# A change to a kernel

A Trainium2 kernel in Tile for eight cores. Each change is traced through the code before it is run; then its result is given, and at the end why.

## The reference

~~~python
import numpy as np
import jax
import jax.numpy as jnp
def _softmax(x, axis=-1):
    return jax.nn.softmax(x, axis=axis)
def _gelu(x):
    return jax.nn.gelu(x, approximate=True)
def _silu(x):
    return jax.nn.silu(x)
def _sigmoid(x):
    return jax.nn.sigmoid(x)
def _layernorm(x, axis=-1, eps=1e-05):
    m = jnp.mean(x, axis=axis, keepdims=True)
    v = jnp.var(x, axis=axis, keepdims=True)
    return (x - m) / jnp.sqrt(v + eps)
def _scatter_add(tgt, idx, src, axis=0):
    return tgt.at[idx].add(src)
def _segment_sum(src, seg, n):
    return jax.ops.segment_sum(src, seg, n)
kernel_name = 'mk_seq_postln_d1_jaxref_r8_7c0e26'
def setup_float32(seed: int=0):
    np.random.seed(seed)
    _w = jnp.asarray
    def _L0_attn_setup():
        import jax, jax.numpy as jnp
        import numpy as np
        B, T, D = (1, 256, 512)
        H, G = (32, 8)
        HD = D // H
        REP = H // G
        KV_DIM = 2 * HD * G
        key = jax.random.key(0)
        k0, k1, k2, k3 = jax.random.split(key, 4)
        x = jax.random.normal(k0, (B, T, D), dtype=jnp.float32)
        Wq = jax.random.normal(k1, (D, D), dtype=jnp.float32) * 0.02
        Wkv = jax.random.normal(k2, (D, KV_DIM), dtype=jnp.float32) * 0.02
        Wo = jax.random.normal(k3, (D, D), dtype=jnp.float32) * 0.02
        bo = jnp.zeros((D,), dtype=jnp.float32)
        return {'x': x, 'Wq': Wq, 'Wkv': Wkv, 'Wo': Wo, 'bo': bo}
    _L0_attn_in = _L0_attn_setup()
    def _L0_ffn_setup():
        import jax, jax.numpy as jnp
        import numpy as np
        B_, S, D_IN, D_OUT = (4, 256, 512, 512)
        N, RANK, ALPHA = (8, 16, 32)
        SCALE = ALPHA / RANK
        key = jax.random.key(0)
        kx, ka, kb, kw, kbias = jax.random.split(key, 5)
        x = jax.random.normal(kx, (B_, S, D_IN), dtype=jnp.float32)
        lora_A = jax.random.normal(ka, (N, RANK, D_IN), dtype=jnp.float32) * (1.0 / np.sqrt(D_IN))
        lora_B = jax.random.normal(kb, (N, D_OUT, RANK), dtype=jnp.float32) * (1.0 / np.sqrt(RANK))
        W = jax.random.normal(kw, (D_OUT, D_IN), dtype=jnp.float32) * (1.0 / np.sqrt(D_IN))
        bias = jax.random.normal(kbias, (D_OUT,), dtype=jnp.float32) * 0.01
        lora_weights = jnp.full((N,), 1.0 / N, dtype=jnp.float32)
        return {'x': x, 'lora_A': lora_A, 'lora_B': lora_B, 'W': W, 'bias': bias, 'lora_weights': lora_weights}
    _L0_ffn_in = _L0_ffn_setup()
    _d = {'L0_attn_x': _L0_attn_in['x'], 'L0_attn_Wq': _L0_attn_in['Wq'], 'L0_attn_Wkv': _L0_attn_in['Wkv'], 'L0_attn_Wo': _L0_attn_in['Wo'], 'L0_attn_bo': _L0_attn_in['bo'], 'L0_ffn_lora_A': _L0_ffn_in['lora_A'], 'L0_ffn_lora_B': _L0_ffn_in['lora_B'], 'L0_ffn_W': _L0_ffn_in['W'], 'L0_ffn_bias': _L0_ffn_in['bias'], 'L0_ffn_lora_weights': _L0_ffn_in['lora_weights']}
    _x0 = _d['L0_attn_x']
    _d['L0_attn_x'] = jax.random.normal(jax.random.fold_in(jax.random.key(0), 1), (1, 1024, 512), dtype=_x0.dtype)
    del _x0
    return _d
def reference_float32(L0_attn_x, L0_attn_Wq, L0_attn_Wkv, L0_attn_Wo, L0_attn_bo, L0_ffn_lora_A, L0_ffn_lora_B, L0_ffn_W, L0_ffn_bias, L0_ffn_lora_weights):
    def _L0_attn_ref(x, Wq, Wkv, Wo, bo):
        import jax, jax.numpy as jnp
        import numpy as np
        B, T, D = (1, 256, 512)
        H, G = (32, 8)
        HD = D // H
        REP = H // G
        KV_DIM = 2 * HD * G
        b, t, d = x.shape
        q = jnp.dot(x, Wq).reshape(b, t, H, HD).transpose(0, 2, 1, 3)
        kv = jnp.dot(x, Wkv).reshape(b, t, G, 2, HD).transpose(2, 3, 0, 1, 4)
        k, v = (kv[:, 0], kv[:, 1])
        k = jnp.broadcast_to(k[:, :, None], (G, b, REP, t, HD)).reshape(b, H, t, HD)
        v = jnp.broadcast_to(v[:, :, None], (G, b, REP, t, HD)).reshape(b, H, t, HD)
        scores = jnp.einsum('bhqd,bhkd->bhqk', q, k)
        causal = jnp.triu(jnp.ones((t, t), dtype=bool), 1)
        scores = jnp.where(causal[None, None], -jnp.inf, scores)
        weights = jax.nn.softmax(scores * (1.0 / HD ** 0.5), axis=-1)
        ctx = jnp.einsum('bhqk,bhkd->bhqd', weights, v)
        ctx = ctx.transpose(0, 2, 1, 3).reshape(b, t, d)
        return jnp.dot(ctx, Wo) + bo
    def _L0_ffn_ref(x, lora_A, lora_B, W, bias, lora_weights):
        import jax, jax.numpy as jnp
        import numpy as np
        B_, S, D_IN, D_OUT = (4, 256, 512, 512)
        N, RANK, ALPHA = (8, 16, 32)
        SCALE = ALPHA / RANK
        h = jnp.einsum('bsd,nrd->nbsr', x, lora_A)
        coef = (SCALE * lora_weights)[:, None, None]
        lora_out = jnp.einsum('nbsr,nor->bso', h, lora_B * coef)
        base = jnp.einsum('bsd,od->bso', x, W) + bias
        return base + lora_out
    x = L0_attn_x
    x = _layernorm(x + _L0_attn_ref(x, L0_attn_Wq, L0_attn_Wkv, L0_attn_Wo, L0_attn_bo), axis=-1)
    x = _layernorm(x + _L0_ffn_ref(x, L0_ffn_lora_A, L0_ffn_lora_B, L0_ffn_W, L0_ffn_bias, L0_ffn_lora_weights), axis=-1)
    return x
_drawn_inputs = setup_float32
def setup_float32(seed=0):
    import zlib
    import numpy as np
    out = dict(_drawn_inputs(seed))
    spreads = {'L0_attn_bo': (0.0, 0.1), 'L0_ffn_lora_weights': (0.125, 0.2)}
    factors = {'L0_attn_Wq': 8.0, 'L0_attn_Wkv': 3.362, 'L0_attn_Wo': 3.759, 'L0_ffn_bias': 8.0}
    for name, (base, spread) in spreads.items():
        noise = np.random.default_rng([zlib.crc32(name.encode()), seed]).standard_normal(out[name].shape)
        drawn = base * np.exp(spread * noise) if base else spread * noise
        out[name] = jnp.asarray(drawn.astype(out[name].dtype))
    for name, factor in factors.items():
        out[name] = (out[name] * factor).astype(out[name].dtype)
    return out
def setup_inputs():
    return {k: jnp.asarray(v).astype(jnp.bfloat16) for k, v in setup_float32(0).items()}
def reference(**inputs):
    out = reference_float32(**{k: v.astype(jnp.float32) for k, v in inputs.items()})
    return jax.tree.map(lambda v: v.astype(jnp.bfloat16), out)
~~~

## The kernel

This version passes the check below.

~~~python
import contextlib
import numpy as np
import ml_dtypes
import concourse.bass as bass
import concourse.tile as tile
from concourse import mybir
from concourse.libnrt import PhysicalAddress, get_dma_mask_from_physical, logical_to_physical_core_id
BF = mybir.dt.bfloat16
F32 = mybir.dt.float32
U32 = mybir.dt.uint32
ACT = mybir.ActivationFunctionType
ALU = mybir.AluOpType
ENG = mybir.EngineType
AX = mybir.AxisListType
EPS = 1e-5
def input_shard_spec():
    return {}
def kernel(tc, ins, outs):
    nc = tc.nc
    x = ins["L0_attn_x"]
    wq, wkv, wo, bo = ins["L0_attn_Wq"], ins["L0_attn_Wkv"], ins["L0_attn_Wo"], ins["L0_attn_bo"]
    la, lb, w, bias, lw = (ins["L0_ffn_lora_A"], ins["L0_ffn_lora_B"], ins["L0_ffn_W"],
                           ins["L0_ffn_bias"], ins["L0_ffn_lora_weights"])
    out = outs[0]
    k_, i_ = np.arange(128)[:, None], np.arange(16)[None, :]
    tab_np = np.zeros((8, 128, 18), np.float32)
    for c in range(8):
        tab_np[c, :, :16] = k_ <= 8 * i_ + c
        tab_np[c, :, 16] = (np.arange(128) // 16) % 2 == 0
        tab_np[c, :, 17] = (np.arange(128) // 16) % 2 == 1
    tab_d = nc.inline_tensor(tab_np.astype(ml_dtypes.bfloat16), name="tab")
    with (
        tc.sbuf_pool(name="const", bufs=1) as cp,
        tc.sbuf_pool(name="xr", bufs=3) as xp,
        tc.sbuf_pool(name="pp", bufs=4) as pp,
        tc.sbuf_pool(name="wk", bufs=2) as wk,
        tc.psum_pool(name="pS", bufs=1) as pS,
        tc.psum_pool(name="pacc", bufs=1) as pacc,
        tc.psum_pool(name="pj", bufs=2) as pj,
        contextlib.ExitStack() as stack,
        tc.manual_schedule(engines={ENG.PE, ENG.Activation, ENG.DVE, ENG.Pool, ENG.SP}),
    ):
        xs = cp.tile([128, 512], BF, name="xs")
        tab = cp.tile([128, 18], BF, name="tab")
        wq_s = cp.tile([128, 4, 512], BF, name="wq_s")
        wkv_s = cp.tile([128, 4, 256], BF, name="wkv_s")
        xa = cp.tile([128, 8, 512], BF, name="xa")
        wo_s = cp.tile([128, 4, 512], BF, name="wo_s")
        w_s = cp.tile([128, 4, 512], BF, name="w_s")
        la_s = cp.tile([128, 512], BF, name="la_s")
        lb_s = cp.tile([128, 4, 8, 16], BF, name="lb_s")
        lw_s = cp.tile([128, 8], BF, name="lw_s")
        bo_s = cp.tile([1, 512], BF, name="bo_s")
        bias_s = cp.tile([1, 512], BF, name="bias_s")
        xr = x[0].rearrange("(kb p) d -> p kb d", p=128)
        xi = x[0].rearrange("(i c) d -> i c d", c=8)
        nc.scalar.dma_start(out=wq_s[:], in_=wq.rearrange("(kt p) n -> p kt n", p=128))
        nc.scalar.dma_start(out=xa[:, 0, :], in_=xr[:, 0, :])
        nc.scalar.preload_act_table_set("natural_log_exp_and_others")
        pid = nc.sync.partition_id()
        nc.sync.dma_start(out=xs[:].unsqueeze(1), in_=xi[:, bass.ds(pid, 1), :])
        nc.sync.dma_start(out=wkv_s[:], in_=wkv.rearrange("(kt p) n -> p kt n", p=128))
        nc.sync.dma_start(out=tab[:].unsqueeze(1), in_=tab_d.rearrange("c k i -> k c i")[:, bass.ds(pid, 1), :])
        nc.sync.dma_start(out=xa[:, 1, :], in_=xr[:, 1, :])
        nc.sync.dma_start(out=xa[:, 2:4, :], in_=xr[:, 2:4, :])
        nc.sync.dma_start(out=xa[:, 4:8, :], in_=xr[:, 4:8, :])
        nc.sync.dma_start(out=w_s[:], in_=w.rearrange("(kt p) n -> p kt n", p=128))
        wo_v = wo.rearrange("(g r d) n -> r g d n", g=8, r=4)
        for r in range(4):
            nc.sync.dma_start(out=wo_s[:, r, :], in_=wo_v[r])
        nc.sync.dma_start(out=la_s[:], in_=la.rearrange("n r d -> (n r) d"))
        nc.sync.dma_start(out=lw_s[:], in_=lw[:].unsqueeze(0).to_broadcast([128, 8]))
        for ob in range(4):
            nc.sync.dma_start(out=lb_s[:, ob], in_=lb.rearrange("n (ob o) r -> o ob n r", o=128)[:, ob])
        nc.sync.dma_start(out=bo_s[:], in_=bo[:].unsqueeze(0))
        nc.sync.dma_start(out=bias_s[:], in_=bias[:].unsqueeze(0))
        zero = cp.tile([128, 512], BF, name="zero")
        ones = cp.tile([128, 2, 32], BF, name="ones")
        vp = cp.tile([128, 8, 8, 32], BF, name="vp")
        row1 = cp.tile([1, 128], BF, name="row1")
        epst = cp.tile([128, 1], F32, name="epst")
        ocol = cp.tile([128, 2], BF, name="ocol")
        ident = cp.tile([128, 128], BF, name="ident")
        every = [cp.tile([64, 7, 512], BF, name=f"every{h}") for h in range(2)]
        nc.vector.memset(zero[:], 0.0)
        nc.vector.memset(ones[:], 0.0)
        nc.vector.memset(ones[:, 0, 0:16], 1.0)
        nc.vector.memset(ones[:, 1, 16:32], 1.0)
        nc.vector.memset(vp[:].rearrange("p a b c -> p (a b c)").bitcast(U32), 0)
        nc.gpsimd.memset(ident[:], 1.0)
        nc.gpsimd.affine_select(out=ident[:], in_=ident[:], compare_op=ALU.is_equal, fill=0.0, base=0,
                                pattern=[[-1, 128]], channel_multiplier=1)
        nc.vector.memset(row1[:], 1.0)
        nc.vector.memset(epst[:], EPS)
        nc.vector.memset(ocol[:, 0:1], 1.0 / 512)
        nc.vector.memset(ocol[:, 1:2], -1.0 / 512)
        for h in range(2):
            nc.gpsimd.memset(every[h][:].rearrange("p a b -> p (a b)").bitcast(U32), 0)
        S = pS.tile([128, 4, 2, 256], F32, name="S")
        acc = [pacc.tile([128, 2, 4, 64], F32, name=f"acc{h}") for h in range(2)]
        def warm(k):
            for _ in range(k):
                nc.tensor.matmul(S[:, 3], lhsT=zero[:, 0:128], rhs=zero[:], start=True, stop=True)
        warm(8)
        xTs = {}
        def transpose_block(key, src, evac):
            ps = pj.tile([128, 4, 128], BF, name="tp", tag="pj")
            for t in range(4):
                nc.tensor.transpose(ps[:, t, :], src[:, 128 * t : 128 * t + 128], ident[:])
            dst = cp.tile([128, 4, 128], BF, name="xsT") if key == "own" else xp.tile([128, 4, 128], BF, name="xT")
            evac(dst[:], ps[:])
            xTs[key] = dst
        def dve_copy(o, i):
            nc.vector.tensor_copy(o, i)
        def act_copy(o, i):
            nc.scalar.copy(o, i)
        kT = cp.tile([128, 8, 128], BF, name="kT")
        wqr = cp.tile([128, 4, 4, 128], BF, name="wqr")
        wkc = cp.tile([128, 4, 128], BF, name="wkc")
        evod = cp.tile([128, 2], F32, name="evod")
        qT = [cp.tile([128, 4, 128], BF, name=f"qT{p}") for p in range(2)]
        wk_v = wkv_s[:].rearrange("p kt (g two d) -> p kt two g d", g=8, two=2)
        def project_T(kb):
            transpose_block(kb, xa[:, kb, :], dve_copy)
        def project_KV(kb):
            ps = pj.tile([128, 2, 128], F32, name="kvps", tag="pj")
            vps = ps[:, 1, :].rearrange("p (j e d) -> p j e d", j=4, e=2)
            for t in range(4):
                nc.tensor.matmul(ps[:, 0, :], lhsT=wkc[:, t, :], rhs=xTs[kb][:, t, :], start=(t == 0), stop=(t == 3),
                                 skip_group_check=True)
            for t in range(4):
                nc.tensor.matmul(vps, lhsT=xTs[kb][:, t, :], rhs=wk_v[:, t, 1], start=False, stop=(t == 3),
                                 skip_group_check=True)
            nc.vector.tensor_copy(kT[:, kb, :], ps[:, 0, :])
            nc.vector.tensor_copy(vp[:, kb].rearrange("p (j e) (h d) -> p j (e h) d", e=2, h=2)[:, :, 0::3, :], vps)
        def project_Q(h):
            hs = slice(64 * h, 64 * h + 64)
            qps = pj.tile([128, 4, 64], F32, name="qps", tag="pj")
            for r in range(4):
                for t in range(4):
                    nc.tensor.matmul(qps[:, r, :], lhsT=wqr[:, t, r, :], rhs=xTs["own"][:, t, hs],
                                     start=(t == 0), stop=(t == 3))
            if h == 0:
                nc.scalar.activation(qT[0][:, :, hs], qps[:], ACT.Copy, scale=evod[:, 0:1])
            else:
                nc.vector.tensor_scalar(qT[0][:, :, hs], qps[:], evod[:, 0:1], None, op0=ALU.mult)
            nc.vector.tensor_scalar(qT[1][:, :, hs], qps[:], evod[:, 1:2], None, op0=ALU.mult)
        batches = [(0, kb, e) for kb in range(4) for e in range(2)] + [(1, kb, e) for kb in range(8) for e in range(2)]
        P_of = {}
        def cut(n):
            h, kb, e = batches[n]
            lo = max(0, 16 * kb - 64 * h)
            return h, kb, e, lo, 64 - lo
        def scores(n):
            h, kb, e, lo, wi = cut(n)
            for j in range(4):
                nc.tensor.matmul(S[:, j, n % 2, 0 : 4 * wi].rearrange("p (r i) -> p r i", r=4),
                                 lhsT=kT[32 * j : 32 * j + 32, kb, :],
                                 rhs=qT[e][32 * j : 32 * j + 32, :, 64 * h + lo : 64 * h + 64], start=True, stop=True)
        def exps(n):
            h, kb, e, lo, wi = cut(n)
            P = P_of[n] = pp.tile([128, 4, 256], BF, name="P")
            nc.scalar.activation(P[:, :, 0 : 4 * wi], S[:, :, n % 2, 0 : 4 * wi], ACT.Exp, scale=0.25)
        def masks(n):
            h, kb, e, lo, wi = cut(n)
            if kb // 4 == h:
                P = P_of[n][:, :, 0 : 4 * wi].rearrange("p j (r i) -> p j r i", r=4)[:, :, :, 0:16]
                nc.vector.tensor_tensor(P, P, tab[:, 0:16].unsqueeze(1).unsqueeze(1).to_broadcast([128, 4, 4, 16]),
                                        op=ALU.mult)
        def weigh(n):
            h, kb, e, lo, wi = cut(n)
            P = P_of[n][:, :, 0 : 4 * wi].rearrange("p j (r i) -> p j r i", r=4)
            for a in range(2):
                for j in range(4):
                    nc.tensor.matmul(acc[h][32 * j : 32 * j + 32, a, :, lo:64],
                                     lhsT=vp[:, kb, 2 * j + e, :] if a == 0 else ones[:, e, :], rhs=P[:, j],
                                     start=(kb == 0 and e == 0 and a == 0), stop=(kb == 4 * h + 3 and e == 1),
                                     skip_group_check=True)
        lw2 = cp.tile([128, 8], F32, name="lw2")
        lbs = cp.tile([128, 4, 128], BF, name="lbs")
        bsT = cp.tile([128, 512], BF, name="bsT")
        w2 = cp.tile([128, 4, 512], BF, name="w2")
        wsum = cp.tile([128, 4], F32, name="wsum")
        woc = cp.tile([128, 4, 512], BF, name="woc")
        bsum = cp.tile([1, 1], F32, name="bsum")
        boc = cp.tile([1, 512], BF, name="boc")
        nmr = cp.tile([1, 2, 128], BF, name="nmr")
        scr = cp.tile([128, 4, 256], F32, name="scr")
        def pool_weights():
            half = 256
            src = wo_s[:]
            while half:
                nc.gpsimd.tensor_tensor(scr[:, :, 0:half], src[:, :, 0:half], src[:, :, half : 2 * half], op=ALU.add)
                src = scr[:]
                half //= 2
            nc.gpsimd.tensor_scalar(wsum[:], scr[:, :, 0], 1.0 / 512, None, op0=ALU.mult)
            nc.gpsimd.tensor_scalar(lw2[:], lw_s[:], 2.0, None, op0=ALU.mult)
            for ob in range(4):
                nc.gpsimd.tensor_tensor(lbs[:, ob].rearrange("p (n r) -> p n r", n=8), lb_s[:, ob],
                                        lw2[:].unsqueeze(2).to_broadcast([128, 8, 16]), op=ALU.mult)
        def center_bo():
            nc.vector.tensor_scalar(boc[:], bo_s[:], 1.0 / 512, 0.0, op0=ALU.mult, op1=ALU.add, accum_out=bsum[:])
            nc.vector.tensor_scalar(boc[:], bo_s[:], bsum[:], None, op0=ALU.subtract)
        def center_wo(r):
            nc.vector.tensor_scalar(woc[:, r, :], wo_s[:, r, :], wsum[:, r : r + 1], None, op0=ALU.subtract)
        def lora_T():
            bps = pj.tile([128, 4, 128], BF, name="bps", tag="pj")
            for ob in range(4):
                nc.tensor.transpose(bps[:, ob, :], lbs[:, ob, :], ident[:])
            nc.vector.tensor_copy(bsT[:], bps[:].rearrange("p a b -> p (a b)"))
        def ffn_weight(t):
            wps = pj.tile([128, 512], F32, name="wps", tag="pj")
            nc.tensor.matmul(wps[:], lhsT=la_s[:, 128 * t : 128 * t + 128], rhs=bsT[:], start=True, stop=False,
                             skip_group_check=True)
            for ob in range(4):
                nc.tensor.matmul(wps[:, 128 * ob : 128 * ob + 128], lhsT=w_s[:, ob, 128 * t : 128 * t + 128],
                                 rhs=ident[:], start=False, stop=False, skip_group_check=True)
            nc.tensor.matmul(wps[:, 128 * t : 128 * t + 128], lhsT=ident[:], rhs=ident[:], start=False, stop=True,
                             skip_group_check=True)
            nc.vector.tensor_copy(w2[:, t, :], wps[:])
        def own_mean():
            mps = pj.tile([1, 128], F32, name="mps", tag="pj")
            for t in range(4):
                nc.tensor.matmul(mps[:], lhsT=ocol[:, 1:2], rhs=xTs["own"][:, t, :], start=(t == 0), stop=(t == 3))
            nc.vector.tensor_copy(nmr[:, 0, :], mps[:])
            nc.vector.tensor_tensor(nmr[:, 1, :], mps[:], nmr[:, 0, :], op=ALU.subtract)
        T = [dict(), dict()]
        def normalise(h):
            lnl = wk.tile([128, 256], F32, name="lnl")
            rec = wk.tile([128, 256], F32, name="rec")
            ctxT = T[h]["ctxT"] = wk.tile([128, 4, 64], BF, name="ctxT")
            nc.scalar.activation(lnl[:], acc[h][:, 1].rearrange("p r i -> p (r i)"), ACT.Ln)
            nc.scalar.activation(rec[:], lnl[:], ACT.Exp, scale=-1.0)
            nc.vector.tensor_tensor(ctxT[:], acc[h][:, 0], rec[:].rearrange("p (r i) -> p r i", r=4), op=ALU.mult)
        def y_start(h):
            hs = slice(64 * h, 64 * h + 64)
            yp = T[h]["yp"] = pj.tile([128, 512], F32, name="yp", tag="pj")
            for t in range(4):
                o = yp[:, 64 * t : 64 * t + 64]
                nc.tensor.matmul(o, lhsT=ident[:], rhs=xTs["own"][:, t, hs], start=(t == 0), stop=False, skip_group_check=True)
                nc.tensor.matmul(o, lhsT=boc[:, 128 * t : 128 * t + 128], rhs=row1[:, 0:64], start=False, stop=False,
                                 skip_group_check=True)
                for a in range(2):
                    nc.tensor.matmul(o, lhsT=row1[:], rhs=nmr[:, a, hs], start=False, stop=False, skip_group_check=True)
        def y_finish(h):
            yp, ctxT = T[h]["yp"], T[h]["ctxT"]
            for t in range(4):
                for r in range(4):
                    nc.tensor.matmul(yp[:, 64 * t : 64 * t + 64], lhsT=woc[:, r, 128 * t : 128 * t + 128], rhs=ctxT[:, r, :],
                                     start=False, stop=(r == 3), skip_group_check=True)
            yT = T[h]["yT"] = wk.tile([128, 256], BF, name="yT")
            sq = T[h]["sq"] = wk.tile([128, 256], BF, name="sq")
            nc.vector.tensor_copy(yT[:], yp[:, 0:256])
            if h == 0:
                nc.gpsimd.tensor_tensor(sq[:], yT[:], yT[:], op=ALU.mult)
            else:
                nc.scalar.activation(sq[:], yp[:, 0:256], ACT.Square)
        def ffn(h):
            yp, yT, sq = T[h]["yp"], T[h]["yT"], T[h]["sq"]
            z = T[h]["z"] = pj.tile([64, 512], F32, name="z", tag="pj")
            lnr = wk.tile([1, 64], F32, name="lnr")
            stdr = wk.tile([1, 64], BF, name="stdr")
            eps2 = T[h]["eps2"] = wk.tile([64, 1], F32, name="eps2")
            for t in range(2):
                nc.tensor.matmul(z[:], lhsT=yT[:, 64 * t : 64 * t + 64], rhs=w2[:, t, :], start=(t == 0), stop=False,
                                 skip_group_check=True)
            for t in range(4):
                nc.tensor.matmul(yp[0:1, 256:320], lhsT=ocol[:, 0:1], rhs=sq[:, 64 * t : 64 * t + 64], start=(t == 0),
                                 stop=(t == 3), skip_group_check=True)
            for t in range(4):
                nc.tensor.matmul(yp[0:64, 320:321], lhsT=sq[:, 64 * t : 64 * t + 64], rhs=ocol[:, 0:1], start=(t == 0),
                                 stop=(t == 3), skip_group_check=True)
            nc.scalar.activation(lnr[:], yp[0:1, 256:320], ACT.Ln, bias=epst[0:1])
            nc.scalar.activation(stdr[:], lnr[:], ACT.Exp, scale=0.5)
            nc.vector.tensor_scalar(eps2[:], yp[0:64, 320:321], EPS, EPS, op0=ALU.add, op1=ALU.mult)
            for t in range(2, 4):
                nc.tensor.matmul(z[:], lhsT=yT[:, 64 * t : 64 * t + 64], rhs=w2[:, t, :], start=False, stop=False,
                                 skip_group_check=True)
            nc.tensor.matmul(z[:], lhsT=stdr[:], rhs=bias_s[:], start=False, stop=True, skip_group_check=True)
        def final_stats(h):
            z = T[h]["z"]
            st2 = wk.tile([64, 6], F32, name="st2")
            mv2 = T[h]["mv2"] = wk.tile([64, 2], F32, name="mv2")
            nc.vector.bn_stats(st2[:], z[:])
            nc.vector.bn_aggr(mv2[:], st2[:])
        def final(h):
            z, mv2 = T[h]["z"], T[h]["mv2"]
            lnv = wk.tile([64, 1], F32, name="lnv")
            rs2 = wk.tile([64, 1], F32, name="rs2")
            mine = T[h]["mine"] = cp.tile([64, 512], BF, name=f"mine{h}")
            nc.scalar.activation(lnv[:], mv2[:, 1:2], ACT.Ln, bias=T[h]["eps2"][:])
            nc.scalar.activation(rs2[:], lnv[:], ACT.Exp, scale=-0.5)
            if h == 0:
                nc.vector.tensor_scalar(mine[:], z[:], mv2[:, 0:1], rs2[:], op0=ALU.subtract, op1=ALU.mult)
            else:
                nmr2 = wk.tile([64, 1], F32, name="nmr2")
                nc.vector.tensor_scalar(nmr2[:], mv2[:, 0:1], rs2[:], -1.0, op0=ALU.mult, op1=ALU.mult)
                nc.scalar.activation(mine[:, 256:512], z[:, 256:512], ACT.Identity, scale=rs2[:], bias=nmr2[:])
                nc.vector.tensor_scalar(mine[:, 0:256], z[:, 0:256], mv2[:, 0:1], rs2[:], op0=ALU.subtract, op1=ALU.mult)
        ov = out[0].rearrange("(h i c) d -> h i c d", h=2, c=8)
        def send(h, cc):
            mine, got, recv = T[h]["mine"], every[h], cc.sems[h]
            for arm in tc.SwitchCoreId([ENG.Pool]):
                rank = arm.logical % 8
                base = arm.logical - rank
                def route(r):
                    src = logical_to_physical_core_id(base + r, arm.node_id_4)
                    dst = logical_to_physical_core_id(base, arm.node_id_4)
                    return PhysicalAddress.from_phys(dst, node_id=arm.pa.node_id), get_dma_mask_from_physical(src, dst)
                if rank == 0:
                    cc.wait_entry_barrier(synchronizes=[every[0][:], every[1][:]])
                    cc.wait_inc(recv, sum(route(r)[1].bit_count() for r in range(1, 8)), acquire=[got[:]])
                else:
                    to, mask = route(rank)
                    cc.remote_dma(got[:, rank - 1, :], mine[:], remote_sem=recv, pid=to.pnc,
                                  routing_id=to.rid, dma_engine_mask=mask)
            nc.sync.dma_start(out=ov[h, :, 0, :], in_=mine[:])
            nc.sync.dma_start(out=ov[h, :, 1:8, :], in_=got[:])
        wq_v = wq_s[:].rearrange("p kt (g r d) -> p kt r g d", g=8, r=4)
        for r in range(4):
            nc.vector.tensor_copy(wqr[:, :, r].rearrange("p kt (g d) -> p kt g d", g=8), wq_v[:, :, r])
        project_T(0)
        transpose_block("own", xs, act_copy)
        nc.vector.tensor_copy(wkc[:].rearrange("p kt (g d) -> p kt g d", g=8), wk_v[:, :, 0])
        nc.vector.tensor_copy(evod[:], tab[:, 16:18])
        warm(4)
        project_Q(0)
        project_KV(0)
        warm(5)
        scores(0)
        scores(1)
        project_T(1)
        pool_weights()
        hooks = {
            0: [lambda: project_KV(1)],
            1: [lambda: project_T(2)],
            2: [lambda: project_KV(2), lambda: project_T(3)],
            4: [lambda: project_KV(3)],
            5: [lambda: project_Q(1)],
            6: [lambda: project_T(4)],
            7: [lambda: project_KV(4), lambda: project_T(5)],
            8: [lambda: lora_T(), lambda: own_mean(), lambda: center_bo()],
            9: [lambda: project_KV(5), lambda: center_wo(0), lambda: center_wo(1)],
            10: [lambda: ffn_weight(0), lambda: normalise(0), lambda: center_wo(2), lambda: center_wo(3)],
            11: [lambda: ffn_weight(1)],
            12: [lambda: ffn_weight(2), lambda: y_start(0), lambda: y_finish(0)],
            13: [lambda: ffn_weight(3), lambda: project_T(6)],
            14: [lambda: ffn(0)],
            15: [lambda: project_KV(6), lambda: project_T(7), lambda: final_stats(0)],
            16: [lambda: final(0)],
            17: [lambda: project_KV(7)],
            18: [lambda: send(0, cc)],
        }
        cc = stack.enter_context(
            tc.collective(replica_groups=[list(range(8))], shared_outs=[every[0][:], every[1][:]], sems=2))
        N = len(batches)
        for n in range(N):
            exps(n)
            if 1 <= n < N - 1:
                scores(n + 1)
            if n >= 1:
                masks(n - 1)
            for f in hooks.get(n, []):
                f()
            if n >= 1:
                weigh(n - 1)
        masks(N - 1)
        y_start(1)
        weigh(N - 1)
        normalise(1)
        y_finish(1)
        ffn(1)
        final_stats(1)
        final(1)
        send(1, cc)
~~~

## The check

Each version is built for the chip and then run in the instruction-level simulator with its race detector on. The run must end, and the outputs must be finite and agree with the reference within bounds. A version can fail by a data race, a semaphore race, a deadlock, NaN or inf, wrong values, a read of memory that it has not written, or a refusal by the build. The simulator fills memory that was never written with NaN and refuses most reads of bytes that still belong to an earlier tile. Tile gives a tile its slot at its first write; tiles of one tag take their slots in the order in which the code first writes them, while other ready work may be reordered; a deadlock over slots is found when the kernel is built. The race detector takes semaphore waits and drains, with what follows from them, as order. Queue order serves between TensorE's matmuls and transposes, except in the row-tile case below; on another engine it does not order a compute instruction's write after an earlier compute instruction's read, whatever the distance. It also counts as data races, when nothing orders them, two engines on one PSUM bank and 32-partition quadrant, reads included; two matmuls from different row tiles of one tiling mode into one bank and quadrant; and two Pool instructions in which different Q7 cores both read or both write the same 16 partitions, the cores being counted from each operand's start partition. A wait on an engine's compute instruction covers its earlier compute instructions. Most reads of SBUF or PSUM bytes last written under another tensor's name are refused, padding included.

## Change 1, to the kernel above

~~~diff
--- before.py
+++ after.py
@@ -29,6 +29,12 @@
         tab_np[c, :, 16] = (np.arange(128) // 16) % 2 == 0
         tab_np[c, :, 17] = (np.arange(128) // 16) % 2 == 1
     tab_d = nc.inline_tensor(tab_np.astype(ml_dtypes.bfloat16), name="tab")
+    sel_np = np.zeros((128, 2, 2, 128), np.float32)
+    for p in range(128):
+        j, e, d = p // 32, p // 16 % 2, p % 16
+        sel_np[32 * j + d, 0, e, p] = 1
+        sel_np[32 * j + 16 + d, 1, e, p] = 1
+    sel_d = nc.inline_tensor(sel_np.reshape(128, 512).astype(ml_dtypes.bfloat16), name="sel")
     with (
         tc.sbuf_pool(name="const", bufs=1) as cp,
         tc.sbuf_pool(name="xr", bufs=3) as xp,
@@ -36,7 +42,7 @@
         tc.sbuf_pool(name="wk", bufs=2) as wk,
         tc.psum_pool(name="pS", bufs=1) as pS,
         tc.psum_pool(name="pacc", bufs=1) as pacc,
-        tc.psum_pool(name="pj", bufs=2) as pj,
+        tc.psum_pool(name="pj", bufs=1) as pj,
         contextlib.ExitStack() as stack,
         tc.manual_schedule(engines={ENG.PE, ENG.Activation, ENG.DVE, ENG.Pool, ENG.SP}),
     ):
@@ -64,29 +70,26 @@
         nc.sync.dma_start(out=xa[:, 1, :], in_=xr[:, 1, :])
         nc.sync.dma_start(out=xa[:, 2:4, :], in_=xr[:, 2:4, :])
         nc.sync.dma_start(out=xa[:, 4:8, :], in_=xr[:, 4:8, :])
+        for ob in range(4):
+            nc.sync.dma_start(out=lb_s[:, ob], in_=lb.rearrange("n (ob o) r -> o ob n r", o=128)[:, ob])
+        nc.sync.dma_start(out=lw_s[:], in_=lw[:].unsqueeze(0).to_broadcast([128, 8]))
+        nc.sync.dma_start(out=la_s[:], in_=la.rearrange("n r d -> (n r) d"))
         nc.sync.dma_start(out=w_s[:], in_=w.rearrange("(kt p) n -> p kt n", p=128))
         wo_v = wo.rearrange("(g r d) n -> r g d n", g=8, r=4)
         for r in range(4):
             nc.sync.dma_start(out=wo_s[:, r, :], in_=wo_v[r])
-        nc.sync.dma_start(out=la_s[:], in_=la.rearrange("n r d -> (n r) d"))
-        nc.sync.dma_start(out=lw_s[:], in_=lw[:].unsqueeze(0).to_broadcast([128, 8]))
-        for ob in range(4):
-            nc.sync.dma_start(out=lb_s[:, ob], in_=lb.rearrange("n (ob o) r -> o ob n r", o=128)[:, ob])
         nc.sync.dma_start(out=bo_s[:], in_=bo[:].unsqueeze(0))
         nc.sync.dma_start(out=bias_s[:], in_=bias[:].unsqueeze(0))
         zero = cp.tile([128, 512], BF, name="zero")
-        ones = cp.tile([128, 2, 32], BF, name="ones")
         vp = cp.tile([128, 8, 8, 32], BF, name="vp")
         row1 = cp.tile([1, 128], BF, name="row1")
         epst = cp.tile([128, 1], F32, name="epst")
         ocol = cp.tile([128, 2], BF, name="ocol")
         ident = cp.tile([128, 128], BF, name="ident")
+        sel = cp.tile([128, 2, 2, 128], BF, name="sel")
         every = [cp.tile([64, 7, 512], BF, name=f"every{h}") for h in range(2)]
         nc.vector.memset(zero[:], 0.0)
-        nc.vector.memset(ones[:], 0.0)
-        nc.vector.memset(ones[:, 0, 0:16], 1.0)
-        nc.vector.memset(ones[:, 1, 16:32], 1.0)
-        nc.vector.memset(vp[:].rearrange("p a b c -> p (a b c)").bitcast(U32), 0)
+        nc.vector.memset(vp[:].rearrange("p a b c -> p (a b c)").bitcast(U32), 0x3F803F80)
         nc.gpsimd.memset(ident[:], 1.0)
         nc.gpsimd.affine_select(out=ident[:], in_=ident[:], compare_op=ALU.is_equal, fill=0.0, base=0,
                                 pattern=[[-1, 128]], channel_multiplier=1)
@@ -94,17 +97,21 @@
         nc.vector.memset(epst[:], EPS)
         nc.vector.memset(ocol[:, 0:1], 1.0 / 512)
         nc.vector.memset(ocol[:, 1:2], -1.0 / 512)
+        nc.sync.dma_start(out=sel[:].rearrange("p a e q -> p (a e q)"), in_=sel_d[:, :])
         for h in range(2):
             nc.gpsimd.memset(every[h][:].rearrange("p a b -> p (a b)").bitcast(U32), 0)
-        S = pS.tile([128, 4, 2, 256], F32, name="S")
-        acc = [pacc.tile([128, 2, 4, 64], F32, name=f"acc{h}") for h in range(2)]
+        S = [pS.tile([128, 3, 512], F32, name=f"S{s}") for s in range(2)]
+        acc = pacc.tile([128, 2, 4, 64], F32, name="acc")
         def warm(k):
             for _ in range(k):
-                nc.tensor.matmul(S[:, 3], lhsT=zero[:, 0:128], rhs=zero[:], start=True, stop=True)
+                nc.tensor.matmul(S[1][:, 2], lhsT=zero[:, 0:128], rhs=zero[:], start=True, stop=True)
         warm(8)
         xTs = {}
-        def transpose_block(key, src, evac):
-            ps = pj.tile([128, 4, 128], BF, name="tp", tag="pj")
+        def transpose_block(key, src, evac, bank=None):
+            if bank is None:
+                ps = pj.tile([128, 4, 128], BF, name="tp", tag="pj")
+            else:
+                ps = bank.bitcast(BF)[:, 0:512].rearrange("p (t i) -> p t i", t=4)
             for t in range(4):
                 nc.tensor.transpose(ps[:, t, :], src[:, 128 * t : 128 * t + 128], ident[:])
             dst = cp.tile([128, 4, 128], BF, name="xsT") if key == "own" else xp.tile([128, 4, 128], BF, name="xT")
@@ -120,62 +127,79 @@
         evod = cp.tile([128, 2], F32, name="evod")
         qT = [cp.tile([128, 4, 128], BF, name=f"qT{p}") for p in range(2)]
         wk_v = wkv_s[:].rearrange("p kt (g two d) -> p kt two g d", g=8, two=2)
-        def project_T(kb):
-            transpose_block(kb, xa[:, kb, :], dve_copy)
-        def project_KV(kb):
-            ps = pj.tile([128, 2, 128], F32, name="kvps", tag="pj")
-            vps = ps[:, 1, :].rearrange("p (j e d) -> p j e d", j=4, e=2)
+        def project_T(kb, bank=None):
+            transpose_block(kb, xa[:, kb, :], dve_copy, bank)
+        def project_KV(kb, bank=None):
+            if bank is None:
+                ps = pj.tile([128, 2, 128], F32, name="kvps", tag="pj")
+            else:
+                ps = bank[:, 0:256].rearrange("p (a k) -> p a k", a=2)
             for t in range(4):
                 nc.tensor.matmul(ps[:, 0, :], lhsT=wkc[:, t, :], rhs=xTs[kb][:, t, :], start=(t == 0), stop=(t == 3),
                                  skip_group_check=True)
             for t in range(4):
-                nc.tensor.matmul(vps, lhsT=xTs[kb][:, t, :], rhs=wk_v[:, t, 1], start=False, stop=(t == 3),
+                nc.tensor.matmul(ps[:, 1, :], lhsT=xTs[kb][:, t, :], rhs=wk_v[:, t, 1], start=False, stop=(t == 3),
                                  skip_group_check=True)
             nc.vector.tensor_copy(kT[:, kb, :], ps[:, 0, :])
-            nc.vector.tensor_copy(vp[:, kb].rearrange("p (j e) (h d) -> p j (e h) d", e=2, h=2)[:, :, 0::3, :], vps)
-        def project_Q(h):
+            nc.vector.tensor_copy(vp[:, kb, :, 0:16], ps[:, 1, :].rearrange("p (g d) -> p g d", g=8))
+        def project_Q(h, bank=None):
             hs = slice(64 * h, 64 * h + 64)
-            qps = pj.tile([128, 4, 64], F32, name="qps", tag="pj")
+            if bank is None:
+                qps = pj.tile([128, 4, 64], F32, name="qps", tag="pj")[:]
+            else:
+                qps = bank[:, 0:256].rearrange("p (r i) -> p r i", r=4)
             for r in range(4):
                 for t in range(4):
                     nc.tensor.matmul(qps[:, r, :], lhsT=wqr[:, t, r, :], rhs=xTs["own"][:, t, hs],
                                      start=(t == 0), stop=(t == 3))
             if h == 0:
-                nc.scalar.activation(qT[0][:, :, hs], qps[:], ACT.Copy, scale=evod[:, 0:1])
-            else:
-                nc.vector.tensor_scalar(qT[0][:, :, hs], qps[:], evod[:, 0:1], None, op0=ALU.mult)
-            nc.vector.tensor_scalar(qT[1][:, :, hs], qps[:], evod[:, 1:2], None, op0=ALU.mult)
-        batches = [(0, kb, e) for kb in range(4) for e in range(2)] + [(1, kb, e) for kb in range(8) for e in range(2)]
+                nc.scalar.activation(qT[0][:, :, hs], qps, ACT.Copy, scale=evod[:, 0:1])
+            else:
+                nc.vector.tensor_scalar(qT[0][:, :, hs], qps, evod[:, 0:1], None, op0=ALU.mult)
+            nc.vector.tensor_scalar(qT[1][:, :, hs], qps, evod[:, 1:2], None, op0=ALU.mult)
+        def chop(pairs):
+            return [pairs[k : k + 3] for k in range(0, len(pairs), 3)]
+        batches = chop([(0, kb, j) for kb in range(4) for j in range(4)])
+        NA = len(batches)
+        batches += chop([(1, kb, j) for kb in range(8) for j in range(4)])
         P_of = {}
-        def cut(n):
-            h, kb, e = batches[n]
-            lo = max(0, 16 * kb - 64 * h)
-            return h, kb, e, lo, 64 - lo
+        def low(h, kb):
+            return max(0, 16 * kb - 64 * h)
+        def runs(n, key):
+            keys = [key(h, kb) for h, kb, j in batches[n]]
+            cuts = [k for k in range(len(keys)) if k == 0 or keys[k] != keys[k - 1]] + [len(keys)]
+            return [(a, z - a, 8 * (64 - low(*batches[n][a][:2]))) for a, z in zip(cuts, cuts[1:])]
         def scores(n):
-            h, kb, e, lo, wi = cut(n)
-            for j in range(4):
-                nc.tensor.matmul(S[:, j, n % 2, 0 : 4 * wi].rearrange("p (r i) -> p r i", r=4),
-                                 lhsT=kT[32 * j : 32 * j + 32, kb, :],
-                                 rhs=qT[e][32 * j : 32 * j + 32, :, 64 * h + lo : 64 * h + 64], start=True, stop=True)
+            for e in range(2):
+                for b, (h, kb, j) in enumerate(batches[n]):
+                    lo = low(h, kb)
+                    w4 = 4 * (64 - lo)
+                    nc.tensor.matmul(S[n % 2][:, b, e * w4 : (e + 1) * w4].rearrange("p (r i) -> p r i", r=4),
+                                     lhsT=kT[32 * j : 32 * j + 32, kb, :],
+                                     rhs=qT[e][32 * j : 32 * j + 32, :, 64 * h + lo : 64 * h + 64],
+                                     start=(e == 0), stop=True, skip_group_check=True)
         def exps(n):
-            h, kb, e, lo, wi = cut(n)
-            P = P_of[n] = pp.tile([128, 4, 256], BF, name="P")
-            nc.scalar.activation(P[:, :, 0 : 4 * wi], S[:, :, n % 2, 0 : 4 * wi], ACT.Exp, scale=0.25)
+            P = P_of[n] = pp.tile([128, 3, 512], BF, name="P")
+            for b, nb, wid in runs(n, low):
+                nc.scalar.activation(P[:, b : b + nb, 0:wid], S[n % 2][:, b : b + nb, 0:wid], ACT.Exp, scale=0.25)
         def masks(n):
-            h, kb, e, lo, wi = cut(n)
-            if kb // 4 == h:
-                P = P_of[n][:, :, 0 : 4 * wi].rearrange("p j (r i) -> p j r i", r=4)[:, :, :, 0:16]
-                nc.vector.tensor_tensor(P, P, tab[:, 0:16].unsqueeze(1).unsqueeze(1).to_broadcast([128, 4, 4, 16]),
-                                        op=ALU.mult)
+            for b, nb, wid in runs(n, lambda h, kb: kb):
+                h, kb, j = batches[n][b]
+                if kb // 4 == h:
+                    P = P_of[n][:, b : b + nb, 0:wid].rearrange("p b (g i) -> p b g i", g=8)[:, :, :, 0:16]
+                    nc.vector.tensor_tensor(P, P, tab[:, 0:16].unsqueeze(1).unsqueeze(1).to_broadcast([128, nb, 8, 16]),
+                                            op=ALU.mult)
         def weigh(n):
-            h, kb, e, lo, wi = cut(n)
-            P = P_of[n][:, :, 0 : 4 * wi].rearrange("p j (r i) -> p j r i", r=4)
-            for a in range(2):
-                for j in range(4):
-                    nc.tensor.matmul(acc[h][32 * j : 32 * j + 32, a, :, lo:64],
-                                     lhsT=vp[:, kb, 2 * j + e, :] if a == 0 else ones[:, e, :], rhs=P[:, j],
-                                     start=(kb == 0 and e == 0 and a == 0), stop=(kb == 4 * h + 3 and e == 1),
-                                     skip_group_check=True)
+            for e in range(2):
+                for b, (h, kb, j) in enumerate(batches[n]):
+                    lo = low(h, kb)
+                    w4 = 4 * (64 - lo)
+                    nc.tensor.matmul(acc[32 * j : 32 * j + 32, e, :, lo:64], lhsT=vp[:, kb, 2 * j + e, :],
+                                     rhs=P_of[n][:, b, e * w4 : (e + 1) * w4].rearrange("p (r i) -> p r i", r=4),
+                                     start=(kb == 0 and e == 0), stop=(kb == 4 * h + 3), skip_group_check=True)
+        def keep_warm():
+            ps = pj.tile([32, 512], F32, name="warm", tag="pj")
+            nc.tensor.matmul(ps[:], lhsT=zero[:, 0:32], rhs=zero[:], start=True, stop=True)
         lw2 = cp.tile([128, 8], F32, name="lw2")
         lbs = cp.tile([128, 4, 128], BF, name="lbs")
         bsT = cp.tile([128, 512], BF, name="bsT")
@@ -225,19 +249,39 @@
             nc.vector.tensor_copy(nmr[:, 0, :], mps[:])
             nc.vector.tensor_tensor(nmr[:, 1, :], mps[:], nmr[:, 0, :], op=ALU.subtract)
         T = [dict(), dict()]
+        def bank_for(h, k, rows=128):
+            if h == 0:
+                return pj.tile([rows, 512], F32, name=f"tail{k}", tag="pj")[:]
+            return S[len(batches) % 2][0:rows, k, :]
+        def collect(h):
+            cs = T[h]["cs"] = wk.tile([128, 2, 256], BF, name="cs")
+            accv = acc[:].rearrange("p e r i -> p e (r i)")
+            if h == 0:
+                nc.vector.tensor_copy(cs[:], accv)
+            else:
+                nc.scalar.copy(cs[:, 0], accv[:, 0])
+                nc.vector.tensor_copy(cs[:, 1], accv[:, 1])
         def normalise(h):
+            cs = T[h]["cs"]
+            ps = bank_for(h, 0)
+            for a in (1, 0):
+                for e in range(2):
+                    nc.tensor.matmul(ps[:, 256 * a : 256 * a + 256], lhsT=sel[:, a, e, :], rhs=cs[:, e],
+                                     start=(a == 1 and e == 0), stop=(e == 1), skip_group_check=True)
             lnl = wk.tile([128, 256], F32, name="lnl")
             rec = wk.tile([128, 256], F32, name="rec")
             ctxT = T[h]["ctxT"] = wk.tile([128, 4, 64], BF, name="ctxT")
-            nc.scalar.activation(lnl[:], acc[h][:, 1].rearrange("p r i -> p (r i)"), ACT.Ln)
+            nc.scalar.activation(lnl[:], ps[:, 256:512], ACT.Ln)
             nc.scalar.activation(rec[:], lnl[:], ACT.Exp, scale=-1.0)
-            nc.vector.tensor_tensor(ctxT[:], acc[h][:, 0], rec[:].rearrange("p (r i) -> p r i", r=4), op=ALU.mult)
+            nc.vector.tensor_tensor(ctxT[:].rearrange("p r i -> p (r i)"), ps[:, 0:256], rec[:], op=ALU.mult)
         def y_start(h):
             hs = slice(64 * h, 64 * h + 64)
-            yp = T[h]["yp"] = pj.tile([128, 512], F32, name="yp", tag="pj")
+            yp = T[h]["yp"] = bank_for(h, 1)
+            for t in range(4):
+                nc.tensor.matmul(yp[:, 64 * t : 64 * t + 64], lhsT=ident[:], rhs=xTs["own"][:, t, hs], start=(t == 0),
+                                 stop=False, skip_group_check=True)
             for t in range(4):
                 o = yp[:, 64 * t : 64 * t + 64]
-                nc.tensor.matmul(o, lhsT=ident[:], rhs=xTs["own"][:, t, hs], start=(t == 0), stop=False, skip_group_check=True)
                 nc.tensor.matmul(o, lhsT=boc[:, 128 * t : 128 * t + 128], rhs=row1[:, 0:64], start=False, stop=False,
                                  skip_group_check=True)
                 for a in range(2):
@@ -255,33 +299,34 @@
                 nc.gpsimd.tensor_tensor(sq[:], yT[:], yT[:], op=ALU.mult)
             else:
                 nc.scalar.activation(sq[:], yp[:, 0:256], ACT.Square)
-        def ffn(h):
-            yp, yT, sq = T[h]["yp"], T[h]["yT"], T[h]["sq"]
-            z = T[h]["z"] = pj.tile([64, 512], F32, name="z", tag="pj")
+        def variance(h):
+            sq = T[h]["sq"]
+            ps = bank_for(h, 0, 64)
+            for t in range(4):
+                nc.tensor.matmul(ps[0:1, 0:64], lhsT=ocol[:, 0:1], rhs=sq[:, 64 * t : 64 * t + 64], start=(t == 0),
+                                 stop=(t == 3), skip_group_check=True)
+            for t in range(4):
+                nc.tensor.matmul(ps[0:64, 64:65], lhsT=sq[:, 64 * t : 64 * t + 64], rhs=ocol[:, 0:1], start=(t == 0),
+                                 stop=(t == 3), skip_group_check=True)
             lnr = wk.tile([1, 64], F32, name="lnr")
-            stdr = wk.tile([1, 64], BF, name="stdr")
+            stdr = T[h]["stdr"] = wk.tile([1, 64], BF, name="stdr")
             eps2 = T[h]["eps2"] = wk.tile([64, 1], F32, name="eps2")
-            for t in range(2):
-                nc.tensor.matmul(z[:], lhsT=yT[:, 64 * t : 64 * t + 64], rhs=w2[:, t, :], start=(t == 0), stop=False,
+            nc.scalar.activation(lnr[:], ps[0:1, 0:64], ACT.Ln, bias=epst[0:1])
+            nc.scalar.activation(stdr[:], lnr[:], ACT.Exp, scale=0.5)
+            nc.vector.tensor_scalar(eps2[:], ps[0:64, 64:65], EPS, EPS, op0=ALU.add, op1=ALU.mult)
+        def ffn_main(h):
+            yT = T[h]["yT"]
+            z = T[h]["z"] = bank_for(h, 2, 64)
+            for t in range(4):
+                nc.tensor.matmul(z, lhsT=yT[:, 64 * t : 64 * t + 64], rhs=w2[:, t, :], start=(t == 0), stop=False,
                                  skip_group_check=True)
-            for t in range(4):
-                nc.tensor.matmul(yp[0:1, 256:320], lhsT=ocol[:, 0:1], rhs=sq[:, 64 * t : 64 * t + 64], start=(t == 0),
-                                 stop=(t == 3), skip_group_check=True)
-            for t in range(4):
-                nc.tensor.matmul(yp[0:64, 320:321], lhsT=sq[:, 64 * t : 64 * t + 64], rhs=ocol[:, 0:1], start=(t == 0),
-                                 stop=(t == 3), skip_group_check=True)
-            nc.scalar.activation(lnr[:], yp[0:1, 256:320], ACT.Ln, bias=epst[0:1])
-            nc.scalar.activation(stdr[:], lnr[:], ACT.Exp, scale=0.5)
-            nc.vector.tensor_scalar(eps2[:], yp[0:64, 320:321], EPS, EPS, op0=ALU.add, op1=ALU.mult)
-            for t in range(2, 4):
-                nc.tensor.matmul(z[:], lhsT=yT[:, 64 * t : 64 * t + 64], rhs=w2[:, t, :], start=False, stop=False,
-                                 skip_group_check=True)
-            nc.tensor.matmul(z[:], lhsT=stdr[:], rhs=bias_s[:], start=False, stop=True, skip_group_check=True)
+        def ffn_bias(h):
+            nc.tensor.matmul(T[h]["z"], lhsT=T[h]["stdr"][:], rhs=bias_s[:], start=False, stop=True, skip_group_check=True)
         def final_stats(h):
             z = T[h]["z"]
             st2 = wk.tile([64, 6], F32, name="st2")
             mv2 = T[h]["mv2"] = wk.tile([64, 2], F32, name="mv2")
-            nc.vector.bn_stats(st2[:], z[:])
+            nc.vector.bn_stats(st2[:], z)
             nc.vector.bn_aggr(mv2[:], st2[:])
         def final(h):
             z, mv2 = T[h]["z"], T[h]["mv2"]
@@ -291,7 +336,7 @@
             nc.scalar.activation(lnv[:], mv2[:, 1:2], ACT.Ln, bias=T[h]["eps2"][:])
             nc.scalar.activation(rs2[:], lnv[:], ACT.Exp, scale=-0.5)
             if h == 0:
-                nc.vector.tensor_scalar(mine[:], z[:], mv2[:, 0:1], rs2[:], op0=ALU.subtract, op1=ALU.mult)
+                nc.vector.tensor_scalar(mine[:], z, mv2[:, 0:1], rs2[:], op0=ALU.subtract, op1=ALU.mult)
             else:
                 nmr2 = wk.tile([64, 1], F32, name="nmr2")
                 nc.vector.tensor_scalar(nmr2[:], mv2[:, 0:1], rs2[:], -1.0, op0=ALU.mult, op1=ALU.mult)
@@ -320,56 +365,75 @@
         for r in range(4):
             nc.vector.tensor_copy(wqr[:, :, r].rearrange("p kt (g d) -> p kt g d", g=8), wq_v[:, :, r])
         project_T(0)
-        transpose_block("own", xs, act_copy)
+        transpose_block("own", xs, act_copy, acc[:].rearrange("p e r i -> p (e r i)"))
         nc.vector.tensor_copy(wkc[:].rearrange("p kt (g d) -> p kt g d", g=8), wk_v[:, :, 0])
         nc.vector.tensor_copy(evod[:], tab[:, 16:18])
-        warm(4)
-        project_Q(0)
-        project_KV(0)
-        warm(5)
+        warm(3)
+        project_Q(0, S[1][:, 0, :])
+        project_KV(0, S[1][:, 1, :])
+        project_T(1)
+        warm(3)
         scores(0)
-        scores(1)
-        project_T(1)
+        project_KV(1)
+        project_T(2, acc[:].rearrange("p e r i -> p (e r i)"))
         pool_weights()
-        hooks = {
-            0: [lambda: project_KV(1)],
-            1: [lambda: project_T(2)],
-            2: [lambda: project_KV(2), lambda: project_T(3)],
-            4: [lambda: project_KV(3)],
-            5: [lambda: project_Q(1)],
-            6: [lambda: project_T(4)],
-            7: [lambda: project_KV(4), lambda: project_T(5)],
-            8: [lambda: lora_T(), lambda: own_mean(), lambda: center_bo()],
-            9: [lambda: project_KV(5), lambda: center_wo(0), lambda: center_wo(1)],
-            10: [lambda: ffn_weight(0), lambda: normalise(0), lambda: center_wo(2), lambda: center_wo(3)],
-            11: [lambda: ffn_weight(1)],
-            12: [lambda: ffn_weight(2), lambda: y_start(0), lambda: y_finish(0)],
-            13: [lambda: ffn_weight(3), lambda: project_T(6)],
-            14: [lambda: ffn(0)],
-            15: [lambda: project_KV(6), lambda: project_T(7), lambda: final_stats(0)],
-            16: [lambda: final(0)],
-            17: [lambda: project_KV(7)],
-            18: [lambda: send(0, cc)],
-        }
         cc = stack.enter_context(
             tc.collective(replica_groups=[list(range(8))], shared_outs=[every[0][:], every[1][:]], sems=2))
+        before = {
+            0: [lambda: project_KV(2)],
+            1: [lambda: project_KV(3)],
+            2: [lambda: project_T(4)],
+            3: [lambda: project_KV(4)],
+            4: [lambda: lora_T(), lambda: own_mean()],
+            5: [lambda: ffn_weight(0)],
+            6: [lambda: ffn_weight(2)],
+            7: [lambda: normalise(0)],
+            8: [lambda: y_start(0), lambda: y_finish(0)],
+            9: [lambda: variance(0)],
+            10: [lambda: ffn_main(0), lambda: ffn_bias(0), lambda: final_stats(0)],
+            11: [lambda: final(0)],
+            12: [lambda: project_KV(6)],
+            13: [lambda: project_KV(7)],
+            14: [lambda: keep_warm()],
+            15: [lambda: keep_warm()],
+        }
+        after = {
+            0: [lambda: project_T(3)],
+            1: [lambda: project_Q(1)],
+            4: [lambda: center_bo()],
+            5: [lambda: ffn_weight(1)],
+            6: [lambda: collect(0), lambda: center_wo(0), lambda: center_wo(1)],
+            7: [lambda: ffn_weight(3), lambda: center_wo(2), lambda: center_wo(3)],
+            8: [lambda: project_T(5)],
+            9: [lambda: project_KV(5)],
+            11: [lambda: project_T(6)],
+            12: [lambda: send(0, cc), lambda: project_T(7)],
+            15: [lambda: keep_warm()],
+        }
         N = len(batches)
         for n in range(N):
             exps(n)
-            if 1 <= n < N - 1:
+            if n < N - 1:
                 scores(n + 1)
             if n >= 1:
                 masks(n - 1)
-            for f in hooks.get(n, []):
+            if n == NA:
+                weigh(n - 1)
+            for f in before.get(n, []):
                 f()
-            if n >= 1:
+            if n >= 1 and n != NA:
                 weigh(n - 1)
+            for f in after.get(n, []):
+                f()
         masks(N - 1)
         y_start(1)
         weigh(N - 1)
+        collect(1)
         normalise(1)
         y_finish(1)
-        ffn(1)
+        ffn_main(1)
+        variance(1)
+        ffn_bias(1)
         final_stats(1)
         final(1)
         send(1, cc)
~~~

### Trace

1. Hunks in the diff's order.
 - `sel_np`/`sel_d`: a new [128, 512] bf16 DRAM constant.
 - `pj` goes from 2 buffers to 1.
 - SP loads are reordered; `ones` goes; `sel` is added; `vp` is preset with 0x3F803F80.
 - `S` becomes two tiles of 3 banks; `acc` becomes one tile of 1 bank; `warm` writes `S[1][:, 2]`.
 - `transpose_block`, `project_KV` and `project_Q` take an optional borrowed bank.
 - Batches become triples (h, kb, j), with both e in one bank; `scores`, `exps`, `masks` and `weigh` follow; `keep_warm` is new.
 - `bank_for` and `collect` are new; `normalise` gathers through `sel`; `ffn` splits into three functions.
 - The prologue, hook tables and tail are rewritten.

2. Space. `S`: 2 × 3 banks; `acc`: 2·4·64·4 = 2048 bytes, one bank; `pj`: 1 bank. The sum is 8, exactly PSUM's count. SBUF grows by 4 KiB (`P`, 4 slots of 3 KiB against 2 KiB), 1 KiB for `sel` and 2 KiB for `cs`; the tiles together stay near half of the partition. Both fit.

3. `vp` preset. 0x3F803F80 is two bf16 ones. Could a conversion through fp32 spoil it? The low seven bits are zero and 0x3F803F80 >> 7 = 0x7F007F needs 23 bits, so fp32 holds it exactly. A raw write is also right. `project_KV` overwrites only `vp[:, kb, :, 0:16]`, so columns 16:32 stay 1.

4. `project_KV` output is now `ps[:, 1, :]`, 128 columns against an rhs of [8, 16]: equal element counts, in g, d order. Its first matmul has start=False, but the K group's `start=(t == 0)` cleared the bank's bits, so V overwrites columns 128:256.

5. Batches. 16 pairs for h=0 make 6 batches (`NA` = 6, the last of one pair); 32 for h=1 make 11, so N = 17. In `scores`, bank b receives e=0 with start, then e=1 without it at columns w4:2·w4, whose bits are clear: overwrite. Both have the same j, so one bank never takes two row tiles in a batch. Between batches n and n+2 on that bank stands `exps(n)`, which waits on one and is awaited by the other.

6. Widths. Batch 3n..3n+2 may straddle kb: batch 1 is (0,3),(1,0),(1,1), with lo 0, 16, 16. `runs(n, low)` gives two activations, widths 512 and 384; `scores` writes 2·4·64 = 512 and 2·4·48 = 384 columns. Nothing unwritten is read. Batch 11 (kb 3,4; h=1) has lo 0 for all, one run; `masks` splits it by kb and masks only kb 4. The last batch has two pairs with lo 48, width 128. The mask view [128, nb, 8, 16] touches the first 16 queries of each (e, r), as needed.

7. `weigh`. For each j the first touch is kb=0, e=0 with start, clearing quadrant j of the bank; e=1 then overwrites clear columns. Batch 1 has j=3 with start and kb=1 for j=0,1, which are other quadrants. These are column tiles with K=128, so row tiles do not differ. Result: rows 32j..+15 hold context and 32j+16..+31 the sums, for group 2j+e.

8. `sel`. For p = 32j+16e+d, `sel[32j+d, 0, e, p]` fetches context and `sel[32j+16+d, 1, e, p]` the sum; the other e contributes zeros. p equals 16g+d, the row order of `wo_s`. In `normalise` only the (a=1, e=0) matmul starts; a=0 finds clear bits, overwrites, then accumulates. Rounding in `cs` is one bf16 step, about 2^-9 relative, alongside bf16 `ctxT`.

9. Shared `acc`. Could `weigh(6)` overwrite h=0? At n=6 the order is `weigh(5)`, `before[6]`, then `collect(0)` in `after[6]`; `weigh(6)` comes at n=7, and Tile adds the wait on `collect`'s DVE read. Earlier, the own transposes are read by ACT, block 2's by DVE, then `weigh(0)` at n=1 waits. A bf16 transpose leaves the bank's bits cleared or unset, and `weigh` starts anew. The bitcast slice is 1 KiB of the bank.

10. Does a one-slot `pj` deadlock? It would need a tile used after the next tile's first write.
 - `tail0` of `normalise(0)`: last read inside it, then `ffn_weight(3)`.
 - `tail1`: `y_start(0)` and `y_finish(0)` are adjacent in `before[8]`; `sq` for h=0 reads `yT`, not `yp`. Then `project_T(5)`.
 - `variance(0)` in `before[9]` reads its tile itself; then `project_KV(5)`.
 - `z` opens in `before[10]` and is last read by `final(0)` in `before[11]`. `after` has no key 10; `scores` and `weigh` use other pools. `project_T(6)` comes in `after[11]`.
 - `lora_T`, `own_mean`, the projections and `ffn_weight` drain themselves; `keep_warm` has no reader and is followed by no stranded use.
 No lifetime overlaps.

11. Production before use. `scores(2)` (kb 1,2) at n=1 follows KV 2 in `before[0]`; `scores(4)` (kb 3) at n=3 follows KV 3 in `before[1]`; `scores(6)` at n=5 needs Q 1, in `after[1]`; `scores(11)` (kb 3,4) at n=10 follows KV 4; `scores(12)` (kb 4,5) at n=11 follows KV 5 in `after[9]`; `scores(14)` (kb 6) at n=13 follows KV 6 in `before[12]`; `scores(15)` (kb 6,7) at n=14 follows KV 7 in `before[13]`. Each `project_T` precedes its KV, and at most two `xT` tiles are alive. `w2` completes in `after[7]`, before `ffn_main(0)`; `boc`, `nmr` and `woc` precede `y_start(0)`/`y_finish(0)`.

12. Borrowed score banks. Q 0 and KV 0 use `S[1]` banks 0 and 1, warm bank 2; `scores(1)` waits for the reads of banks 0 and 1. Bank 2 has no reader after `warm`: is that a row tile hazard? `warm` uses all 128 rows, another tiling mode than 32-row scores, so queue order serves. In the tail `17 % 2` = 1: `S[1]` was last read by `exps(15)`, and `scores(16)` uses `S[0]`. `y_start(1)` on bank 1 waits for `exps(15)`. Its K=1 matmuls all sit in row tile 0. Normalise and variance share bank 0 in sequence, with `ctxT`'s read between; `z` has bank 2.

13. PSUM collisions. `collect(1)` reads `acc` by ACT and by DVE in one bank and quadrants. Unordered, the Trainium skill's PSUM page says reads against reads collide. Tile serializes any same-bank pair of two engines within a tensor, so a wait stands between them. The Ln and eps2 reads in `variance`, and the two reads of `yp` and of `z` for h=1, are the same case. `normalise` orders its own through `rec`.

14. The second group in `variance` starts on quadrants 0 and 1 after the first group is complete, so clearing its bits does no harm. In `y_start` only t=0 starts, and the other identities overwrite clear columns. `P` slots: `exps(n)` needs `weigh(n-4)`, issued at n-3. `sel`'s load waits on no compute. `send(0)` follows `final(0)`; its semaphores and DMAs are unaltered.

15. Forecast. No fault was found. The riskiest new access is `weigh(6)` restarting the single `acc`, closed by `6: [lambda: collect(0), ...` preceding it and Tile's wait; next is `z` in the one-slot `pj`, closed by the absence of a key 10 in `after`. Remaining doubt lies in builder checks on the bitcast bank and the memset constant. The version is expected to pass.

Verdict before the run: it passes the check (chance of passing: 80 in 100).

### Result

The version passed the check.

## Why change 1 passed

A near version produced NaN or inf:

~~~text
concourse.bass_interp.WorkerFailure: Worker process crashed during simulation: 1 (exit code 1), 2 (exit code 1), 3 (exit code 1), 4 (exit code 1), 5 (exit code 1), 6 (exit code 1), 7 (exit code 1), 8 (exit code 1)
Worker 1 raised bass_rust.NonfiniteError: dt.float32@mv2_1446_set+1:[[2, 64], [1, 1]]_acted has 8 nan elements, 12.5%
(The other workers' errors are in this exception's `raised`, and on stderr.)
~~~

From that version to this one:

~~~diff
--- before.py
+++ after.py
@@ -166,8 +166,8 @@
         def low(h, kb):
             return max(0, 16 * kb - 64 * h)
-        def runs(n):
-            widths = [8 * (64 - low(h, kb)) for h, kb, j in batches[n]]
-            cuts = [k for k in range(len(widths)) if k == 0 or widths[k] != widths[k - 1]] + [len(widths)]
-            return [(a, z - a, widths[a]) for a, z in zip(cuts, cuts[1:])]
+        def runs(n, key):
+            keys = [key(h, kb) for h, kb, j in batches[n]]
+            cuts = [k for k in range(len(keys)) if k == 0 or keys[k] != keys[k - 1]] + [len(keys)]
+            return [(a, z - a, 8 * (64 - low(*batches[n][a][:2]))) for a, z in zip(cuts, cuts[1:])]
         def scores(n):
             for e in range(2):
@@ -181,8 +181,8 @@
         def exps(n):
             P = P_of[n] = pp.tile([128, 3, 512], BF, name="P")
-            for b, nb, wid in runs(n):
+            for b, nb, wid in runs(n, low):
                 nc.scalar.activation(P[:, b : b + nb, 0:wid], S[n % 2][:, b : b + nb, 0:wid], ACT.Exp, scale=0.25)
         def masks(n):
-            for b, nb, wid in runs(n):
+            for b, nb, wid in runs(n, lambda h, kb: kb):
                 h, kb, j = batches[n][b]
                 if kb // 4 == h:
@@ -307,5 +307,5 @@
                                  stop=(t == 3), skip_group_check=True)
             for t in range(4):
-                nc.tensor.matmul(ps[0:64, 64:65], lhsT=sq[:, 64 * t : 64 * t + 64], rhs=ocol[:, 0:1], start=False,
+                nc.tensor.matmul(ps[0:64, 64:65], lhsT=sq[:, 64 * t : 64 * t + 64], rhs=ocol[:, 0:1], start=(t == 0),
                                  stop=(t == 3), skip_group_check=True)
             lnr = wk.tile([1, 64], F32, name="lnr")
~~~

The easiest break is the second group in `variance`. Its output `ps[0:64, 64:65]` spans quadrants 0 and 1, while the first group's `ps[0:1, 0:64]` lies in quadrant 0 alone. The PSUM page states the deciding rule: `first_mm` clears written bits over the bank only in the quadrants its output touches, and a matmul without it adds where the bit is set. So `start=(t == 0)` on the second group is what drops old data in rows 32 to 63.

The near version had `start=False` there. For h=1, `bank_for(h, 0)` is the bank that `normalise(1)` filled with context and sums across 128 rows, so column 64 of quadrant 1 still held an unnormalised context value with its bit set. The four matmuls added onto it and `eps2` took `(stale + mean square + EPS) * EPS`. A stale value more negative than about 100,000 times the row's variance makes `mv2[:, 1:2]` plus `eps2` negative, and its Ln is NaN. The message fits: 8 of 64 elements, no more than the 32 exposed rows. That it was h=1 is likely; the message names neither half nor rows. The other printed difference is a separate fault: with runs cut by width, batch 11 is one run headed by kb 3, so `masks` skips its two kb 4 pairs. That gives wrong but finite values, not a NaN.

The original kernel had the same start on `yp[0:64, 320:321]`, though there `y_start` had already cleared the bank and nothing had written column 320 since. Restarting is safe because the first group is complete and never accumulates again.

On a chip. No chip run of this version is shown, and a pass in the simulator leaves that open.

The trace in hindsight. The forecast was right. Step 14 decided it: "The second group in `variance` starts on quadrants 0 and 1 after the first group is complete". It showed that the clear does no harm, but not that it is needed: rows 32 to 63 lie outside the first group's quadrant. Step 6, where `masks` splits batch 11 by kb, covers the near version's other difference. Recounted: 8 PSUM banks, 6 + 11 = 17 batches, widths 512 and 384 in batch 1, 128 in the last. The pass settles, for this build and simulator, the doubts of step 15 over the bitcast bank and the memset constant. Step 13 rests on Tile's same-bank serialization, not on a printed wait.

To carry over. When a matmul group moves into a reused PSUM bank beside another group, check that every 32-partition quadrant of its output is cleared by a start, not only the quadrants that the neighbouring group touches.
